# A change to a kernel

A Trainium2 kernel in raw Bass. Each change is traced through the code before it is run; then its result is given, and at the end why.

## The inputs

The reference program's inputs, by name, type and shape:

~~~text
x: float32 [32, 64, 512]
ctx_4096: float32 [32, 64, 512]
mask_1x1xSxS2_ff0: float32 [1, 1, 64, 64]
g_xattn: float32 [1]
g_ffn: float32 [1]
L0_xattn_Wq: float32 [4096, 512]
L0_xattn_Wk: float32 [1024, 512]
L0_xattn_Wv: float32 [1024, 512]
L0_xattn_Wo: float32 [512, 4096]
L0_xattn_q_norm_w: float32 [128]
L0_xattn_k_norm_w: float32 [128]
L0_ffn_gate_w: float32 [16, 512]
L0_ffn_w_gate_up: float32 [16, 256, 512]
L0_ffn_w_down: float32 [16, 512, 128]
L0_ffn_shared_w_gate_up: float32 [1024, 512]
L0_ffn_shared_w_down: float32 [512, 512]
~~~

## The kernel

This version passes the check below. Parts that the changes do not touch are left out, as marked.

~~~python
from contextlib import ExitStack
import numpy as np
import concourse.bass as bass
from concourse import mybir
F32 = mybir.dt.float32
F32R = mybir.dt.float32r
BF16 = mybir.dt.bfloat16
I32 = mybir.dt.int32
U32 = mybir.dt.uint32
ALU = mybir.AluOpType
ACT = mybir.ActivationFunctionType
AX = mybir.AxisListType.X
P = 128
B, S, D = 32, 64, 512
T = B * S
KD = D // P
H, KVH, HD = 32, 8, 128
HG = H // KVH
NT = T // P
CT = 2 * P
NC = T // CT
CB = CT // S
STEPS = KVH * NC
E, EI = 16, 128
SI = 512
NB = (2 * T + E * (P - 1)) // P
PAIRS = (NB - 3) // 2
EPS = 1e-5
LN2_GROUPS = ((0, 8), (8, 14), (14, 16))
KV_PIECES = ((0, 1024), (1024, 2048), (2048, 4096), (4096, 6144), (6144, 8192))
def build(nc, x, ctxT, wk, wv, w_att, w_shd, mask, g_x, g_f, q_w, k_w, gate, w_gu, w_dn, out):
    kbuf = nc.dram_tensor("kbuf", [STEPS, P, CT], F32, kind="Internal").ap()
    vbuf = nc.dram_tensor("vbuf", [STEPS, P, CT], F32, kind="Internal").ap()
    h2buf = nc.dram_tensor("h2buf", [T, D], F32, kind="Internal").ap()
    ybuf = nc.dram_tensor("ybuf", [NB * P, D], F32, kind="Internal").ap()
    slotbuf = nc.dram_tensor("slotbuf", [NB * P, 1], I32, kind="Internal").ap()
# ... lines 37 to 40 left out
    with ExitStack() as ctx:
        def sb(name, shape, dt=F32, stack=ctx):
            return stack.enter_context(nc.sbuf_tensor(name, shape, dt))
        def sem(name):
            return ctx.enter_context(nc.semaphore(name))
        ident = sb("ident", [P, P])
# ... lines 47 to 66 left out
        with ExitStack() as a:
            W = [[sb(f"w{p}{'hl'[q]}", [P, 4096], F32R, a) for q in range(2)] for p in range(2)]
# ... lines 69 to 153 left out
        PS = [ctx.enter_context(nc.psum_tensor(f"ps{q}", [P, 512], F32)) for q in range(8)]
# ... lines 155 to 165 left out
        w0_in, w_hi, w_lo, acc_zero = sem("w0_in"), sem("w_hi"), sem("w_lo"), sem("acc_zero")
        wr_in, kt_in, vt_in = sem("wr_in"), sem("kt_in"), sem("vt_in")
        q_done, q_copy, q_sq, ss_done, q_var, q_rt = (
            sem("q_done"), sem("q_copy"), sem("q_sq"), sem("ss_done"), sem("q_var"), sem("q_rt"))
# ... lines 170 to 172 left out
        ss_turned, v_split, pT_hi = sem("ss_turned"), sem("v_split"), sem("pT_hi")
        pT_done, pT_evac, pv_done, a_hi, a_lo, o_done, acc_done = (
            sem("pT_done"), sem("pT_evac"), sem("pv_done"), sem("a_hi"), sem("a_lo"), sem("o_done"),
            sem("acc_done"))
# ... lines 177 to 201 left out
        def _(sp):
# ... lines 203 to 205 left out
            for z, (c0, c1) in enumerate(KV_PIECES):
                if z == 3:
                    sp.dma_start(xt[0][:], x[0]).then_inc(x_in, 16)
                src = (wk, wv)[c0 // 4096][:, c0 % 4096:c0 % 4096 + c1 - c0]
                sp.dma_start(accf[:, c0:c1], src).then_inc(kvw_in[z], 16)
            sp.dma_start(qkw[:, 0:1], q_w).then_inc(setup_in, 16)
            sp.dma_start(qkw[:, 1:2], k_w).then_inc(setup_in, 16)
# ... lines 213 to 240 left out
            sp.dma_start(graw[:], gate).then_inc(g_in, 16)
            def next_loads(i, x_tiles=None):
                sp.wait_ge(s_done, i + 1)
                sp.dma_start(kt[:].rearrange("p b t -> p (b t)"), kbuf[i + 1]).then_inc(kt_in, 16)
                sp.wait_ge(v_split, 2 * i + 2)
                sp.dma_start(vt[:].rearrange("p b t -> p (b t)"), vbuf[i + 1]).then_inc(vt_in, 16)
                if x_tiles is not None:
                    x_tiles()
                sp.wait_ge(w_hi, i + 8)
                sp.wait_ge(w_lo, i + 8)
                sp.dma_start(wraw[:], w_att[i + NC]).then_inc(wr_in, 16)
# ... lines 252 to 258 left out
                def x_tiles():
                    for q in range(2):
                        sp.wait_ge(x1_done, 2 * t + 1 + q)
                        sp.dma_start(xt3[q][:], x[2 * t + 2 + q]).then_inc(x3_in[q], 16)
# ... lines 263 to 287 left out
            def load_gate_up(c, done=wgu_in):
                sp.wait_ge(gu_done, 8 * c + 8)
                sp.dma_start(wgu[:, bass.ds(4 * c, 4), :],
                             w_gu[bass.ds(4 * c, 4)].rearrange("e p n -> p e n")).then_inc(done, 16)
# ... lines 292 to 296 left out
            def store_block(b, q):
                sp.wait_ge(ye_ok, b + 3)
                sp.dma_start(y_t[b], ye[q][:]).then_inc(y_st[q], 16)
# ... lines 300 to 310 left out
        def _(pool):
            pool.memset(mhalf[:], -0.5).then_inc(pool_const, 1)
            pool.memset(ident[:], 0.0).then_inc(ident_ok, 1)
            pool.wait_ge(ident_ok, 1)
            pool.affine_select(out=ident[:], in_=ident[:], compare_op=ALU.not_equal, fill=1.0, base=0,
# ... lines 316 to 335 left out
            pool.wait_ge(kvw_lo, len(KV_PIECES))
            pool.memset(accf[:, 4096:8192], 0.0).then_inc(acc_zero, 1)
            pool.wait_ge(hT_lo, NT)
            pool.wait_ge(v_stored, 16 * NT + 16)
            pool.wait_ge(k_stored, 16 * NT + 16)
            pool.memset(ones32[:], 1.0).then_inc(acc_zero, 1)
            for t in (ah, al):
                pool.memset(t[:, 1].rearrange("p h b s -> p (h b s)").bitcast(F32), 0.0).then_inc(acc_zero, 1)
            def inverse_root(j):
                pool.wait_ge(q_var, j + 1)
                pool.tensor_tensor(qr[:], qv[:], mhalf[:, 0:8], ALU.pow).then_inc(q_rt, 1)
            def split_v(j):
                pool.wait_ge(vt_in, 16 * j + 16)
                pool.wait_ge(pv_done, 2 * j + 2)
                pool.sem_inc(pool_mark, 1)
                pool.tensor_copy(vhl[0][:], vt[:]).then_inc(v_split, 1)
                pool.wait_ge(v_split, 2 * j + 1)
                pool.tensor_tensor(vhl[1][:], vt[:], vhl[0][:], ALU.subtract).then_inc(v_split, 1)
# ... lines 354 to 356 left out
            pool.wait_ge(w_lo, 8)
            pool.memset(accf[:, 0:4096], 0.0).then_inc(acc_zero, 1)
            with pool.Fori(1, STEPS) as j:
                inverse_root(j)
# ... lines 361 to 364 left out
            pool.wait_ge(shd_hi, 1)
            pool.wait_ge(o_done, 2 * STEPS + 1)
            pool.tensor_tensor(W[1][0][:, 2048:4096], draw[:], W[1][0][:, 0:2048], ALU.subtract).then_inc(shd_lo, 1)
            pool.wait_ge(slot_ok, 1)
            pool.wait_ge(zero_st, 16)
            for s in range(2):
                for n in range(NT):
                    pool.indirect_dma_start(slotbuf, bass.IndirectOffsetOnAxis(sli[:, s, n:n + 1], 0),
                                            tok[:, n:n + 1], None).then_inc(scat, 16)
            pool.wait_ge(sidx_ok, 1)
            for q in range(4):
                pool.wait_ge(h2_stored[q], 16 * (NT // 4) + 16)
            def gather_block(b, q):
                pool.wait_ge(xgT_done, b + 1)
                pool.tensor_copy(icur[q][:], sidx[:, bass.ds(b, 1)]).then_inc(ic_ok, 1)
                pool.wait_ge(ic_ok, b + 1)
                pool.sem_inc(pool_mark, 1)
                pool.indirect_dma_start(xg[q][:], None, h2buf,
                                        bass.IndirectOffsetOnAxis(icur[q][:, 0:1], 0)).then_inc(xg_in[q], 16)
# ... lines 384 to 395 left out
        def group_of(n):
            return 1 + sum(n >= n1 for n0, n1 in LN2_GROUPS)
        def h2_ready(n):
            if n < 4:
                return h2_done, n + 1
            return (h2_done, 5 + (n - 5) // 2) if n % 2 else (h2_act, 1 + (n - 4) // 2)
        def pv_view(bp, b2):
            return PS[4 + b2][:, bp * 256:(bp + 1) * 256].rearrange("p (h s) -> p h s", s=S)
        def split_product(pe, dst, l_hi, l_lo, r_hi, r_lo, first, last):
            pe.matmul(dst, l_hi, r_lo, start=first, stop=False)
            pe.matmul(dst, l_lo, r_hi, start=False, stop=False)
            return pe.matmul(dst, l_hi, r_hi, start=False, stop=last)
        @block.tensor
        def _(pe):
# ... lines 410 to 413 left out
            def kv_half(j, cp, tt):
                for k in range(KD):
                    if j == 0 and k % 2 == 0:
                        pe.wait_ge(kvw_lo, k // 2 + 1)
                    w = slice((j % 2) * 2048 + k * 512, (j % 2) * 2048 + (k + 1) * 512)
                    ts = slice(tt * P, (tt + 1) * P)
                    mm = split_product(pe, PS[j][:], c_hi[cp][:, k, ts], c_lo[cp][:, k, ts],
                                       W[j // 2][0][:, w], W[j // 2][1][:, w], k == 0, k == KD - 1)
                return mm
            with pe.Fori(0, NC // 2) as m:
                for cp in range(2):
                    for tt in range(2):
# ... lines 426 to 443 left out
                        for j in range(2):
# ... lines 445 to 448 left out
                            mm.then_inc(kT_done, 1)
            def q_head(hp, h, chunk, w):
                for k in range(KD):
                    c0 = k * 512 + (2 * hp + h) * P
                    hc = [hT[:, bass.ds(chunk, 1), x_, k, :].rearrange("p a t -> p (a t)") for x_ in range(2)]
                    mm = split_product(pe, PS[hp][:, h * CT:(h + 1) * CT], w[0][:, c0:c0 + P],
                                       w[1][:, c0:c0 + P], hc[0], hc[1], k == 0, k == KD - 1)
                return mm
            def scores(j):
                pe.wait_ge(q_copy, 2 * j + 2)
                pe.wait_ge(kt_in, 16 * j + 16)
                for hp in range(2):
                    for b in range(CB):
                        for h in range(2):
                            mm = pe.matmul(PS[3][h * S:(h + 1) * S, (CB * hp + b) * S:(CB * hp + b + 1) * S],
                                           qs[:, hp, b, h], kt[:, b, :], start=True, stop=True)
                mm.then_inc(s_done, 1)
            def q_sums(j):
                pe.wait_ge(q_sq, 2 * j + 2)
                squares = sq[:].rearrange("p a b h s -> p (a b) (h s)")
                for r in range(4):
                    rows = slice(32 * r, 32 * r + 32)
                    mm = pe.matmul(PS[2][rows, 0:256], ones32[:], squares[:, :, rows], start=True, stop=True)
                mm.then_inc(ss_done, 1)
            def project_out(bp, w_o, heads):
                for h in heads:
                    c0 = 2048 + h * 512
                    lh, ll = (t[:, bp, h].rearrange("p b s -> p (b s)") for t in (ah, al))
                    mm = split_product(pe, PS[6 + bp][:], lh, ll, w_o[0][:, c0:c0 + 512],
                                       w_o[1][:, c0:c0 + 512], h == 0, h == HG - 1)
                if heads[-1] == HG - 1:
                    mm.then_inc(o_done, 1)
            def transpose_probs(i):
                for m in range(4):
                    if m % 2 == 0:
                        pe.wait_ge(p_ready, 2 * i + 1 + m // 2)
                    src = pb[:, CB * (m // 2) + 2 * (m % 2):CB * (m // 2) + 2 * (m % 2) + 2, :]
                    mm = pe.transpose(PS[2 + m % 2][:, m // 2 * P:(m // 2 + 1) * P], src.rearrange("p b s -> p (b s)"), ident[:])
                mm.then_inc(pT_done, 1)
            def probs_v(i):
                pe.wait_ge(v_split, 2 * i + 2)
                pe.wait_ge(a_hi, 4 * i + 4)
                pe.wait_ge(a_lo, 4 * i + 4)
                for bp in range(2):
                    pe.wait_ge(pT_hi, 2 * i + 1 + bp)
                    pe.wait_ge(pT_evac, 2 * i + 1 + bp)
                    for z, (v_part, p_part) in enumerate(((0, 1), (1, 0), (0, 0))):
                        for b2 in range(2):
                            rows = slice(b2 * S, (b2 + 1) * S)
                            mm = pe.matmul(PS[4 + b2][:, bp * 256:(bp + 1) * 256], vhl[v_part][rows, bp, :],
                                           pt[p_part][rows, bp, :], start=(z == 0), stop=(z == 2))
                            if bp == 1 and z == 2:
                                mm.then_inc(pv_done, 1)
            def step(i, chunk_q, w_q, w_o, w_before, q_ready, o_ready):
                if q_ready is not None:
                    pe.wait_ge(w_lo, q_ready)
                pe.wait_ge(q_sq, 2 * i + 1)
                q_head(0, 0, chunk_q, w_q)
                q_head(0, 1, chunk_q, w_q).then_inc(q_done, 1)
                pe.wait_ge(q_sq, 2 * i + 2)
                q_head(1, 0, chunk_q, w_q)
                transpose_probs(i)
                q_head(1, 1, chunk_q, w_q).then_inc(q_done, 1)
                probs_v(i)
                scores(i + 1)
                q_sums(i + 1)
                pe.wait_ge(acc_done, 2 * i + 1)
                project_out(1, w_before, (0, 1, 2, 3))
                pe.wait_ge(w_lo, o_ready)
                pe.wait_ge(a_hi, 4 * i + 6)
                pe.wait_ge(a_lo, 4 * i + 6)
                pe.wait_ge(acc_done, 2 * i + 2)
                project_out(0, w_o, (0, 1, 2, 3))
            pe.wait_ge(w_lo, 4)
            for hp in range(2):
                q_head(hp, 0, 0, W[0])
                q_head(hp, 1, 0, W[0]).then_inc(q_done, 1)
            scores(0)
            pe.wait_ge(acc_zero, 4)
            q_sums(0)
            def group(i0, p, last=False):
                step(i0, 1, W[p], W[p], W[1 - p], None, i0 + 8)
                with pe.Fori(0, NC - 2) as t:
                    step(i0 + 1 + t, t + 2, W[p], W[p], W[p], None, i0 + 8)
                if not last:
                    step(i0 + NC - 1, 0, W[1 - p], W[p], W[p], i0 + 12, i0 + 8)
            with pe.Fori(0, KVH // 2 - 1) as gg:
                for p in range(2):
                    group(2 * NC * gg + NC * p, p)
            group(STEPS - 2 * NC, 0)
            group(STEPS - NC, 1, last=True)
            pe.wait_ge(acc_done, 2 * STEPS - 1)
            pe.wait_ge(a_hi, 4 * STEPS)
            pe.wait_ge(a_lo, 4 * STEPS)
            project_out(1, W[1], (0, 1, 2, 3))
            transpose_probs(STEPS - 1)
            probs_v(STEPS - 1)
            pe.wait_ge(a_hi, 4 * STEPS + 2)
            pe.wait_ge(a_lo, 4 * STEPS + 2)
            pe.wait_ge(acc_done, 2 * STEPS)
            project_out(0, W[1], (0, 1, 2, 3))
            pe.wait_ge(a_hi, 4 * STEPS + 4)
            pe.wait_ge(a_lo, 4 * STEPS + 4)
            pe.wait_ge(acc_done, 2 * STEPS + 1)
            project_out(1, W[1], (0, 1, 2, 3))
            pe.wait_ge(g_lo_ok, 1)
            def transpose_h2(n):
                pe.wait_ge(*h2_ready(n))
                if n >= 4:
                    pe.wait_ge(h2T_lo, n - 3)
                for k in range(KD):
                    mm = pe.transpose(PS[n % 4][:, k * P:(k + 1) * P], h2[n % 4][:, k * P:(k + 1) * P], ident[:])
                mm.then_inc(h2T_done, 1)
            for n in range(4):
                transpose_h2(n)
            for c in range(4):
                if c < 3:
                    for n in range(4 * c + 4, 4 * c + 8):
                        transpose_h2(n)
                pe.wait_ge(h2T_hi, 4 * c + 4)
                pe.wait_ge(h2T_lo, 4 * c + 4)
                if c == 2:
                    pe.wait_ge(acc_done, 2 * STEPS + 3)
                for k in range(KD):
                    for x_ in (1, 0):
                        mm = pe.matmul(PS[4 + c][:], g_hl[:, k, :], hT[:, 2 * c:2 * c + 2, x_, k, :],
                                       start=(k == 0 and x_ == 1), stop=(k == KD - 1 and x_ == 0))
                mm.then_inc(lg_done, 1)
            def gate_up(c, it, halves=(0, 1)):
                if halves[0] == 0:
                    pe.wait_ge(act_f, 4 * c + it + 1)
                for u in halves:
                    for k in range(KD):
                        c0 = k * 2 * SI + u * SI + it * P
                        mm = split_product(pe, PS[2 * (it % 2) + u][:], W[0][0][:, c0:c0 + P],
                                           W[0][1][:, c0:c0 + P], hT[:, bass.ds(2 * c, 2), 0, k, :],
                                           hT[:, bass.ds(2 * c, 2), 1, k, :], k == 0, k == KD - 1)
                    mm.then_inc(gu_done, 1)
            def down(c, it):
                pe.wait_ge(act_lo, 4 * c + it + 1)
                for tl in range(4):
                    if it == 0:
                        pe.wait_ge(sh_done, 4 * c + tl + 1)
                    c0 = it * 512
                    mm = split_product(pe, PS[4 + tl][:], W[1][1][:, c0 + tl * P:c0 + (tl + 1) * P],
                                       W[1][1][:, 2048 + c0 + tl * P:2048 + c0 + (tl + 1) * P],
                                       W[1][0][:, c0:c0 + 512], W[1][0][:, 2048 + c0:2048 + c0 + 512],
                                       it == 0, it == 3)
                    if it == 3:
                        mm.then_inc(dn_done, 1)
            def shared(c):
                for it in range(3):
                    gate_up(c, it)
                down(c, 0)
                gate_up(c, 3)
                for it in range(1, 4):
                    down(c, it)
# ... lines 606 to 633 left out
            pe.wait_ge(sh_done, 16)
            pe.transpose(PS[7][:, 0:NB], srowf[:], ident[0:NB, 0:NB]).then_inc(srowT, 1)
            gate_up(3, 1)
            gate_up(3, 2)
            def expert_T(b, q):
                pe.wait_ge(xg_in[q], 8 * (b - q) + 16)
                for k in range(KD):
                    mm = pe.transpose(PS[q][:, k * P:(k + 1) * P], xg[q][:, k * P:(k + 1) * P], ident[:])
                mm.then_inc(xgT_done, 1)
            def expert_gate_up(b, q, e, ks):
                for k in ks:
                    mm = pe.matmul(PS[2 + q][:, 0:2 * EI], xgT[q][:, k, :],
                                   wgu[:, bass.ds(e, 1), k * 2 * EI:(k + 1) * 2 * EI].rearrange("p a n -> p (a n)"),
                                   start=(k == 0), stop=(k == KD - 1))
                if ks[-1] == KD - 1:
                    mm.then_inc(eg_done, 1)
            def expert_of(b, early=False):
                e = pe.value_load(ebi[0:1, bass.ds(b, 1)], min_val=0, max_val=E - 1)
                if early:
                    return e, pe.value_load(ebw[0:1, bass.ds(b, 1)], min_val=16, max_val=32)
                return e
            def expert_down(b, q):
                e = expert_of(b)
                pe.wait_ge(eT_evac, b + 1)
                pe.wait_ge(ye_ok, b + 1)
                pe.matmul(PS[5 + q][:], acteT[:], wdn[:, bass.ds(e, 1), :].rearrange("p a n -> p (a n)"),
                          start=True, stop=True).then_inc(ed_done, 1)
# ... lines 661 to 673 left out
            def expert_step(b, q, early=False):
# ... lines 675 to 682 left out
                pe.wait_ge(e_act, b + 1)
                pe.transpose(PS[4][:, 0:P], acte[:], ident[:]).then_inc(eT_done, 1)
                expert_gate_up(b + 1, 1 - q, e, (2, 3))
                expert_down(b, q)
# ... lines 687 to 694 left out
            pe.wait_ge(e_act, NB)
            pe.transpose(PS[4][:, 0:P], acte[:], ident[:]).then_inc(eT_done, 1)
            expert_down(NB - 1, 0)
            pe.wait_ge(ye_ok, NB + 2)
# ... lines 699 to 703 left out
        def _(act):
# ... lines 705 to 707 left out
            act.wait_ge(ctx_in, 16)
            act.copy(c_hi[0][:], craw[:]).then_inc(ctx_hi, 1)
            for z, (c0, c1) in enumerate(KV_PIECES):
                act.wait_ge(kvw_in[z], 16)
                act.copy(W[c0 // 4096][0][:, c0 % 4096:c0 % 4096 + c1 - c0], accf[:, c0:c1]).then_inc(kvw_hi, 1)
            act.wait_ge(setup_in, 96)
            act.activation(tg[:], gcol[:], ACT.Tanh).then_inc(const_act, 1)
            act.wait_ge(const_dve, 1)
            def split_first(slices):
                for z in slices:
                    act.copy(W[0][0][:, z * 512:(z + 1) * 512], accf[:, z * 512:(z + 1) * 512]).then_inc(w_hi, 1)
            def kv_tile(c, n, cp, tt, n_last=False):
                if tt == 1:
                    act.wait_ge(ctx_in, 16 * c + 32)
                    act.copy(c_hi[1 - cp][:], craw[:]).then_inc(ctx_hi, 1)
                for j in range(2):
                    act.wait_ge(k_done, 2 * n + 1 + j)
# ... lines 725 to 731 left out
                for j in range(2):
                    act.wait_ge(v_done, 2 * n + 1 + j)
                    act.copy(vo[:, j * 512:(j + 1) * 512], PS[2 + j][:]).then_inc(v_evac, 1)
                act.wait_ge(hT_done, n + 1)
                act.copy(hT[:, bass.ds(c, 1), 0, :, tt * P:(tt + 1) * P].rearrange("p a k t -> p (a k) t"),
# ... lines 737 to 752 left out
            def q_out(hp, j):
                act.wait_ge(q_done, 2 * j + 1 + hp)
                act.copy(qs[:, hp], q_view(hp)).then_inc(q_copy, 1)
            def squares(hp, j):
                act.wait_ge(ss_done, j + 1)
                act.activation(sq[:, hp], q_view(hp), ACT.Square).then_inc(q_sq, 1)
            def exps(j):
                for hp in range(2):
                    act.wait_ge(s_sub, 2 * j + 1 + hp)
                    act.activation(pb[:, CB * hp:CB * hp + CB, :], pb[:, CB * hp:CB * hp + CB, :], ACT.Exp).then_inc(
                        s_exp, 1)
            for hp in range(2):
                q_out(hp, 0)
                squares(hp, 0)
            split_first(range(4, 8))
            exps(0)
            def probs_hi(i):
                act.wait_ge(pT_done, i + 1)
                for bp in range(2):
                    act.copy(pt[0][:, bp, :], PS[2 + bp][:, 0:HG * S]).then_inc(pT_hi, 1)
            def a_hi_tile(i, bp):
                if bp == 1:
                    act.wait_ge(o_done, 2 * i + 1)
                    act.wait_ge(a_lo, 4 * i + 6)
                for b2 in range(2):
                    act.wait_ge(pv_done, 2 * i + 3 + b2)
                    act.copy(ah[:, bp, :, b2, :], pv_view(bp, b2)).then_inc(a_hi, 1)
            def split_slice(i, w, sl):
                act.wait_ge(wr_in, 16 * i + 16)
                act.copy(w[0][:, bass.ds(sl * 512, 512)] if not isinstance(sl, int) else
                         w[0][:, sl * 512:(sl + 1) * 512], wraw[:]).then_inc(w_hi, 1)
            def act_step(i, w, sl):
                act.wait_ge(s_done, i + 1)
                q_out(0, i + 1)
                squares(0, i + 1)
                probs_hi(i)
                q_out(1, i + 1)
                squares(1, i + 1)
                a_hi_tile(i, 0)
                a_hi_tile(i, 1)
                split_slice(i, w, sl)
                exps(i + 1)
            with act.Fori(0, KVH // 2 - 1) as gg:
                for p in range(2):
                    i0 = 2 * NC * gg + NC * p
                    with act.Fori(0, NC) as t:
                        act_step(i0 + t, W[1 - p], t)
            act.wait_ge(g_in, 16)
            act.wait_ge(const_dve, 2)
            act.copy(g_hl[:, :, 0:E], graw[:].rearrange("p (k e) -> p k e", k=KD)).then_inc(g_hi_ok, 1)
            for p in range(2):
                i0 = STEPS - 2 * NC + NC * p
# ... lines 805 to 810 left out
            act.wait_ge(shd_in, 16)
            act.copy(W[1][0][:, 0:2048], draw[:]).then_inc(shd_hi, 1)
            for n in range(NT):
                act.wait_ge(h2T_done, n + 1)
# ... lines 815 to 822 left out
            for c in range(4):
                act.wait_ge(lg_done, c + 1)
                act.copy(lgT[:, c * 512:(c + 1) * 512], PS[4 + c][0:E, :]).then_inc(lg_evac, 1)
                act.copy(lgT2[:, c * 512:(c + 1) * 512], PS[4 + c][2 * E:3 * E, :]).then_inc(lg_evac, 1)
            def xT_out(b, q):
                act.wait_ge(xgT_done, b + 3)
                act.copy(xgT[q][:].rearrange("p k t -> p (k t)"), PS[q][:]).then_inc(xgT_evac, 1)
            def silu_split(c, first=False):
                for it in range(4):
# ... lines 832 to 840 left out
                    act.wait_ge(act_f, 4 * c + it + 3)
                    act.copy(W[1][1][:, it * 512:(it + 1) * 512], aft[0][:]).then_inc(act_hi, 1)
            silu_split(0, first=True)
            with act.Fori(1, 3) as c:
                silu_split(c)
            silu_split(3)
            def silu(b, q):
                act.wait_ge(eg_done, b + 1)
                act.activation(sge[:], PS[2 + q][:, 0:EI], ACT.Silu).then_inc(e_sil, 1)
            xT_out(1, 1)
            silu(0, 0)
            def act_block(b, q):
                if not isinstance(b, int) or b + 2 < NB:
                    act.wait_ge(eg_done, b + 1)
                    xT_out(b + 2, q)
                act.wait_ge(e_act, b + 1)
                silu(b + 1, 1 - q)
# ... lines 858 to 863 left out
        def _(dve):
# ... lines 865 to 879 left out
            def rest_first(slices):
                for z in slices:
                    dve.wait_ge(w_hi, z + 1)
                    cs = slice(z * 512, (z + 1) * 512)
                    dve.tensor_tensor(W[0][1][:, cs], accf[:, cs], W[0][0][:, cs], ALU.subtract).then_inc(w_lo, 1)
            def kv_tile(c, n, cp, tt, n_last=False):
# ... lines 886 to 890 left out
                dve.wait_ge(ln_mv, n + 1)
                dve.tensor_scalar(ve1[:], mv1[:, 1:2], EPS, None, ALU.add).then_inc(ln_var, 1)
                if tt == 1:
                    dve.wait_ge(ctx_hi, c + 2)
# ... lines 895 to 922 left out
            for n in range(NT - 4, NT):
                kv_tile(n // 2, n, n // 2 % 2, n % 2, n_last=(n == NT - 1))
            def add_out(count, bp, tile):
                dve.wait_ge(o_done, count)
                dst = accf[:, bass.ds(tile * D, D)] if not isinstance(tile, int) else \
                    accf[:, tile * D:(tile + 1) * D]
                dve.tensor_tensor(dst, PS[6 + bp][:], dst, ALU.add).then_inc(acc_done, 1)
            def a_rest(i, bp):
                for b2 in range(2):
                    dve.wait_ge(a_hi, 4 * i + 5 + 2 * bp + b2)
                    dve.tensor_tensor(al[:, bp, :, b2, :], pv_view(bp, b2), ah[:, bp, :, b2, :],
                                      ALU.subtract).then_inc(a_lo, 1)
            def softmax(j, *meanwhile):
                per_row = lambda t: t[:].unsqueeze(2).to_broadcast([P, 8, S])
                dve.wait_ge(ss_done, j + 2)
                dve.transpose(sst[:].rearrange("p b r -> p (b r)"), PS[2][:, 0:256]).then_inc(ss_turned, 1)
                dve.wait_ge(ss_turned, j + 1)
                dve.tensor_scalar(qv[:], sst[:, :, 0], HD * EPS, None, ALU.add).then_inc(q_var, 1)
                half = lambda t, hp: t[:, CB * hp:CB * hp + CB, :]
                half_row = lambda t, hp: t[:, CB * hp:CB * hp + CB].unsqueeze(2).to_broadcast([P, CB, S])
                if meanwhile:
                    meanwhile[0]()
                dve.wait_ge(q_rt, j + 1)
                dve.wait_ge(s_done, j + 1)
                dve.tensor_tensor(pb[:], PS[3][:].rearrange("p (b s) -> p b s", s=S), per_row(qr),
                                  ALU.mult).then_inc(s_scaled, 1)
                dve.wait_ge(s_scaled, j + 1)
                dve.tensor_tensor(pb[:], pb[:], maskb[:].unsqueeze(1).to_broadcast([P, 8, S]),
                                  ALU.add).then_inc(s_masked, 1)
                dve.wait_ge(s_masked, j + 1)
                dve.tensor_reduce(mx[:], pb[:], AX, ALU.max).then_inc(s_max, 1)
                dve.wait_ge(s_max, j + 1)
                for hp in range(2):
                    dve.tensor_tensor(half(pb, hp), half(pb, hp), half_row(mx, hp), ALU.subtract).then_inc(s_sub, 1)
                if meanwhile:
                    meanwhile[1]()
                dve.wait_ge(s_exp, 2 * j + 2)
                dve.tensor_reduce(sm[:], pb[:], AX, ALU.add).then_inc(s_sum, 1)
                dve.wait_ge(s_sum, j + 1)
                dve.reciprocal(rc[:], sm[:]).then_inc(s_rcp, 1)
                dve.wait_ge(s_rcp, j + 1)
                for hp in range(2):
                    dve.tensor_tensor(half(pb, hp), half(pb, hp), half_row(rc, hp), ALU.mult).then_inc(p_ready, 1)
            def probs_lo(i):
                for bp in range(2):
                    dve.wait_ge(pT_hi, 2 * i + 1 + bp)
                    dve.tensor_tensor(pt[1][:, bp, :], PS[2 + bp][:, 0:HG * S], pt[0][:, bp, :],
                                      ALU.subtract).then_inc(pT_evac, 1)
            def slice_lo(i, w, sl):
                dve.wait_ge(w_hi, i + 9)
                ws = bass.ds(sl * 512, 512) if not isinstance(sl, int) else slice(sl * 512, (sl + 1) * 512)
                dve.tensor_tensor(w[1][:, ws], wraw[:], w[0][:, ws], ALU.subtract).then_inc(w_lo, 1)
            def residual(n, b):
                row = acc[:, n, :] if isinstance(n, int) else acc[:, bass.ds(n, 1), :].rearrange("p a d -> p (a d)")
                st = st3[:, n, :] if isinstance(n, int) else st3[:, bass.ds(n, 1), :].rearrange("p a d -> p (a d)")
                dve.wait_ge(x3_in[b], 8 * (n - b) + 16)
                dve.scalar_tensor_tensor(out=row, in0=row, scalar=tg[:, 0:1], in1=xt3[b][:],
                                         op0=ALU.mult, op1=ALU.add).then_inc(x1_done, 1)
                dve.wait_ge(x1_done, n + 1)
                dve.bn_stats(st, row).then_inc(st_done, 1)
            def dve_step(i, w, sl, tile, tile_before, complete=(None, None)):
                probs_lo(i)
                if complete[0] is not None:
                    residual(complete[0], 1)
                a_rest(i, 0)
                if complete[1] is not None:
                    residual(complete[1], 0)
                def while_root():
                    add_out(2 * i + 1, 1, tile_before)
                    a_rest(i, 1)
                softmax(i + 1, while_root, lambda: add_out(2 * i + 2, 0, tile))
                slice_lo(i, w, sl)
            dve.wait_ge(v_stored, 16 * NT + 16)
            dve.wait_ge(k_stored, 16 * NT + 16)
            softmax(0, lambda: rest_first(range(4, 8)), lambda: None)
            dve.wait_ge(pool_const, 10)
            dve.tensor_copy(trib[:], tri[:]).then_inc(tri_ok, 1)
            dve.memset(g_hl[:].rearrange("p k e -> p (k e)").bitcast(F32), 0.0).then_inc(const_dve, 1)
            dve.wait_ge(acc_zero, 5)
            def group(i0, p):
                dve_step(i0, W[1 - p], 0, 0, NT - 1)
                with dve.Fori(0, NC - 2) as t:
                    dve_step(i0 + 1 + t, W[1 - p], t + 1, 2 * t + 2, 2 * t + 1)
                dve_step(i0 + NC - 1, W[1 - p], NC - 1, NT - 2, NT - 3)
            with dve.Fori(0, KVH // 2 - 1) as gg:
                for p in range(2):
                    group(2 * NC * gg + NC * p, p)
            dve.wait_ge(g_hi_ok, 1)
            dve.wait_ge(const_dve, 2)
            dve.tensor_tensor(g_hl[:, :, 2 * E:3 * E], graw[:].rearrange("p (k e) -> p k e", k=KD), g_hl[:, :, 0:E],
                              ALU.subtract).then_inc(g_lo_ok, 1)
            group(STEPS - 2 * NC, 0)
            i0 = STEPS - NC
            dve_step(i0, W[0], 0, 0, NT - 1)
            dve.wait_ge(const_act, 1)
            dve_step(i0 + 1, W[0], 1, 2, 1, (None, 0))
            with dve.Fori(0, NC - 3) as t:
                dve_step(i0 + 2 + t, W[0], t + 2, 2 * t + 4, 2 * t + 3, (2 * t + 1, 2 * t + 2))
            def statistics(z):
                n0, n1 = LN2_GROUPS[z]
                for n in range(n0, n1):
                    dve.wait_ge(st_done, n + 1)
                    dve.bn_aggr(mv3[:, n, :], st3[:, n, :]).then_inc(mv_done, 1)
                dve.wait_ge(mv_done, n1)
                dve.tensor_scalar(ve3[:, n0:n1], mv3[:, n0:n1, 1], EPS, None, ALU.add).then_inc(var3, 1)
            def normalise(n):
                dve.wait_ge(rt3, group_of(n))
                if n >= 4:
                    dve.wait_ge(h2_stored[n % 4], 16 * (n // 4) + 16)
                dve.tensor_scalar(h2[n % 4][:], acc[:, n, :], mv3[:, n, 0:1], rs3[:, n:n + 1], ALU.subtract,
                                  ALU.mult).then_inc(h2_done, 1)
            def shift(z):
                ts = slice(*LN2_GROUPS[z])
                dve.wait_ge(rt3, z + 1)
                dve.scalar_tensor_tensor(out=nb3[:, ts], in0=mv3[:, ts, 0], scalar=-1.0, in1=rs3[:, ts],
                                         op0=ALU.mult, op1=ALU.mult).then_inc(nb_ok, 1)
            def h2T_rest(n):
                dve.wait_ge(h2T_hi, n + 1)
                part = [hT[:, n // 2, x_, :, (n % 2) * P:(n % 2 + 1) * P] for x_ in range(2)]
                dve.tensor_tensor(part[1], PS[n % 4][:].rearrange("p (k t) -> p k t", k=KD), part[0],
                                  ALU.subtract).then_inc(h2T_lo, 1)
            i = STEPS - 1
            add_out(2 * i + 1, 1, 13)
            probs_lo(i)
            statistics(0)
            a_rest(i, 0)
            a_rest(i, 1)
            residual(11, 1)
            residual(12, 0)
            for n in range(4):
                normalise(n)
            shift(0)
            dve.wait_ge(acc_done, 2 * i + 3)
            residual(13, 1)
            statistics(1)
            slice_lo(i, W[0], NC - 1)
            add_out(2 * i + 2, 0, 14)
            dve.wait_ge(acc_done, 2 * i + 4)
            residual(14, 0)
            add_out(2 * i + 3, 1, 15)
            shift(1)
            for n in range(4):
                h2T_rest(n)
                if n % 2:
                    normalise(n + 4)
            dve.wait_ge(acc_done, 2 * i + 5)
            residual(15, 1)
            statistics(2)
            for n in range(4, NT):
                h2T_rest(n)
                if n % 2 and n + 4 < NT:
                    normalise(n + 4)
                if n == 6:
                    shift(2)
            def shared_in(c, it):
                dve.wait_ge(sil, 4 * c + it + 1)
                dve.wait_ge(gu_done, 8 * c + 2 * it + 2)
                if not (isinstance(c, int) and c == 0 and it == 0):
                    dve.wait_ge(act_lo, 4 * c + it)
                dve.tensor_tensor(aft[0][:], PS[2 * (it % 2) + 1][:], sgt[0][:], ALU.mult).then_inc(act_f, 1)
                dve.wait_ge(act_f, 4 * c + it + 3)
                dve.wait_ge(act_hi, 4 * c + it + 1)
                dve.tensor_tensor(W[1][1][:, 2048 + it * 512:2048 + (it + 1) * 512], aft[0][:],
                                  W[1][1][:, it * 512:(it + 1) * 512], ALU.subtract).then_inc(act_lo, 1)
            def shared_out(c):
                for tl in range(4):
                    dve.wait_ge(dn_done, 4 * c + tl + 1)
                    n = 4 * c + tl
                    dst = accf[:, n * D:(n + 1) * D] if isinstance(n, int) else accf[:, bass.ds(n * D, D)]
                    dve.scalar_tensor_tensor(out=dst, in0=PS[4 + tl][:], scalar=tg[:, 1:2], in1=dst,
                                             op0=ALU.mult, op1=ALU.add).then_inc(sh_done, 1)
            def shared(c):
                for it in range(4):
                    shared_in(c, it)
                shared_out(c)
            links = [0]
            def link(ins):
                links[0] += 1
                ins.then_inc(rt_dve, 1)
                dve.wait_ge(rt_dve, links[0])
# ... lines 1103 to 1133 left out
            dve.tensor_copy(ra[:].rearrange("p n e -> p (n e)"), PS[5][:, 0:NT * E]).then_inc(rank_out, 1)
            dve.tensor_scalar(stb[:], PS[6][:, 0:E], 1.0 / P, None, ALU.mult).then_inc(rank_out, 1)
            shared_in(0, 2)
            dve.wait_ge(rank_out, 2)
# ... lines 1138 to 1167 left out
            def gated(b, q):
                dve.wait_ge(e_sil, b + 1)
                dve.tensor_tensor(acte[:], PS[2 + q][:, EI:2 * EI], sge[:], ALU.mult).then_inc(e_act, 1)
            gated(0, 0)
            def dve_block(b, q):
                dve.wait_ge(eT_done, b + 1)
                dve.tensor_copy(acteT[:], PS[4][:, 0:P]).then_inc(eT_evac, 1)
                if not isinstance(b, int) or b + 1 < NB:
                    gated(b + 1, 1 - q)
                dve.wait_ge(ed_done, b + 1)
                dve.wait_ge(y_st[q], 8 * (b - q) + 16)
                dve.tensor_copy(ye[q][:], PS[5 + q][:]).then_inc(ye_ok, 1)
# ... lines 1180 to 1202 left out
def kernel(**inputs):
# ... lines 1204 to 1207 left out
    pt = np.ascontiguousarray
    def by_k(w):
        return w.reshape(w.shape[0], KD, P).transpose(2, 1, 0)
    def halves(w):
        return pt(by_k(w).reshape(P, KD, 2, 512).transpose(0, 2, 1, 3).reshape(P, 4096))
# ... lines 1213 to 1234 left out
    aps = {k: nc.dram_tensor(f"in_{k}", v.shape, mybir.dt.from_np(v.dtype), kind="ExternalInput").ap()
           for k, v in arrays.items()}
    out = nc.dram_tensor("out_0", (NT, P, D), F32, kind="ExternalOutput").ap()
# ... lines 1238 to 1241 left out
~~~

## The check

Each version is built for the chip and then run in the instruction-level simulator with its race detector on. The run must end, and the outputs must be finite and agree with the reference within bounds. A version can fail by a data race, a semaphore race, a deadlock, NaN or inf, wrong values, a read of memory that it has not written, or a refusal by the build. The simulator fills memory that was never written with NaN and refuses most reads of bytes that still belong to an earlier tile. The race detector takes semaphore waits and drains, with what follows from them, as order. Queue order serves between TensorE's matmuls and transposes, except in the row-tile case below; on another engine it does not order a compute instruction's write after an earlier compute instruction's read, whatever the distance. It also counts as data races, when nothing orders them, two engines on one PSUM bank and 32-partition quadrant, reads included; two matmuls from different row tiles of one tiling mode into one bank and quadrant; and two Pool instructions in which different Q7 cores both read or both write the same 16 partitions, the cores being counted from each operand's start partition. A wait on an engine's compute instruction covers its earlier compute instructions. Most reads of SBUF or PSUM bytes last written under another tensor's name are refused, padding included.

## Change 1, to the kernel above

~~~diff
--- before.py
+++ after.py
@@ -340,7 +340,7 @@
             pool.wait_ge(k_stored, 16 * NT + 16)
             pool.memset(ones32[:], 1.0).then_inc(acc_zero, 1)
             for t in (ah, al):
-                pool.memset(t[:, 1].rearrange("p h b s -> p (h b s)").bitcast(F32), 0.0).then_inc(acc_zero, 1)
+                pool.memset(t[:].rearrange("p a h b s -> p (a h b s)").bitcast(F32), 0.0).then_inc(acc_zero, 1)
             def inverse_root(j):
                 pool.wait_ge(q_var, j + 1)
                 pool.tensor_tensor(qr[:], qv[:], mhalf[:, 0:8], ALU.pow).then_inc(q_rt, 1)
@@ -483,7 +483,8 @@
                     if m % 2 == 0:
                         pe.wait_ge(p_ready, 2 * i + 1 + m // 2)
                     src = pb[:, CB * (m // 2) + 2 * (m % 2):CB * (m // 2) + 2 * (m % 2) + 2, :]
-                    mm = pe.transpose(PS[2 + m % 2][:, m // 2 * P:(m // 2 + 1) * P], src.rearrange("p b s -> p (b s)"), ident[:])
+                    c0 = m % 2 * HG * S + m // 2 * P
+                    mm = pe.transpose(PS[0][:, c0:c0 + P], src.rearrange("p b s -> p (b s)"), ident[:])
                 mm.then_inc(pT_done, 1)
             def probs_v(i):
                 pe.wait_ge(v_split, 2 * i + 2)
@@ -499,7 +500,12 @@
                                            pt[p_part][rows, bp, :], start=(z == 0), stop=(z == 2))
                             if bp == 1 and z == 2:
                                 mm.then_inc(pv_done, 1)
-            def step(i, chunk_q, w_q, w_o, w_before, q_ready, o_ready):
+            def project_tile(i, bp, w_o):
+                pe.wait_ge(a_hi, 4 * i + 6 + 2 * bp)
+                pe.wait_ge(a_lo, 4 * i + 6 + 2 * bp)
+                pe.wait_ge(acc_done, 2 * i + 3 + bp)
+                project_out(bp, w_o, (0, 1, 2, 3))
+            def step(i, chunk_q, w_q, w_o, q_ready, o_ready):
                 if q_ready is not None:
                     pe.wait_ge(w_lo, q_ready)
                 pe.wait_ge(q_sq, 2 * i + 1)
@@ -507,18 +513,15 @@
                 q_head(0, 1, chunk_q, w_q).then_inc(q_done, 1)
                 pe.wait_ge(q_sq, 2 * i + 2)
                 q_head(1, 0, chunk_q, w_q)
+                q_head(1, 1, chunk_q, w_q).then_inc(q_done, 1)
+                pe.wait_ge(q_sq, 2 * i + 3)
                 transpose_probs(i)
-                q_head(1, 1, chunk_q, w_q).then_inc(q_done, 1)
-                probs_v(i)
                 scores(i + 1)
                 q_sums(i + 1)
-                pe.wait_ge(acc_done, 2 * i + 1)
-                project_out(1, w_before, (0, 1, 2, 3))
                 pe.wait_ge(w_lo, o_ready)
-                pe.wait_ge(a_hi, 4 * i + 6)
-                pe.wait_ge(a_lo, 4 * i + 6)
-                pe.wait_ge(acc_done, 2 * i + 2)
-                project_out(0, w_o, (0, 1, 2, 3))
+                for bp in range(2):
+                    project_tile(i - 1, bp, w_o)
+                probs_v(i)
             pe.wait_ge(w_lo, 4)
             for hp in range(2):
                 q_head(hp, 0, 0, W[0])
@@ -527,30 +530,22 @@
             pe.wait_ge(acc_zero, 4)
             q_sums(0)
             def group(i0, p, last=False):
-                step(i0, 1, W[p], W[p], W[1 - p], None, i0 + 8)
+                step(i0, 1, W[p], W[1 - p], None, i0 + 8)
                 with pe.Fori(0, NC - 2) as t:
-                    step(i0 + 1 + t, t + 2, W[p], W[p], W[p], None, i0 + 8)
+                    step(i0 + 1 + t, t + 2, W[p], W[p], None, i0 + 8)
                 if not last:
-                    step(i0 + NC - 1, 0, W[1 - p], W[p], W[p], i0 + 12, i0 + 8)
+                    step(i0 + NC - 1, 0, W[1 - p], W[p], i0 + 12, i0 + 8)
             with pe.Fori(0, KVH // 2 - 1) as gg:
                 for p in range(2):
                     group(2 * NC * gg + NC * p, p)
             group(STEPS - 2 * NC, 0)
             group(STEPS - NC, 1, last=True)
-            pe.wait_ge(acc_done, 2 * STEPS - 1)
-            pe.wait_ge(a_hi, 4 * STEPS)
-            pe.wait_ge(a_lo, 4 * STEPS)
-            project_out(1, W[1], (0, 1, 2, 3))
+            project_tile(STEPS - 2, 0, W[1])
             transpose_probs(STEPS - 1)
+            project_tile(STEPS - 2, 1, W[1])
             probs_v(STEPS - 1)
-            pe.wait_ge(a_hi, 4 * STEPS + 2)
-            pe.wait_ge(a_lo, 4 * STEPS + 2)
-            pe.wait_ge(acc_done, 2 * STEPS)
-            project_out(0, W[1], (0, 1, 2, 3))
-            pe.wait_ge(a_hi, 4 * STEPS + 4)
-            pe.wait_ge(a_lo, 4 * STEPS + 4)
-            pe.wait_ge(acc_done, 2 * STEPS + 1)
-            project_out(1, W[1], (0, 1, 2, 3))
+            project_tile(STEPS - 1, 0, W[1])
+            project_tile(STEPS - 1, 1, W[1])
             pe.wait_ge(g_lo_ok, 1)
             def transpose_h2(n):
                 pe.wait_ge(*h2_ready(n))
@@ -568,7 +563,7 @@
                 pe.wait_ge(h2T_hi, 4 * c + 4)
                 pe.wait_ge(h2T_lo, 4 * c + 4)
                 if c == 2:
-                    pe.wait_ge(acc_done, 2 * STEPS + 3)
+                    pe.wait_ge(acc_done, 2 * STEPS + 4)
                 for k in range(KD):
                     for x_ in (1, 0):
                         mm = pe.matmul(PS[4 + c][:], g_hl[:, k, :], hT[:, 2 * c:2 * c + 2, x_, k, :],
@@ -769,11 +764,9 @@
             def probs_hi(i):
                 act.wait_ge(pT_done, i + 1)
                 for bp in range(2):
-                    act.copy(pt[0][:, bp, :], PS[2 + bp][:, 0:HG * S]).then_inc(pT_hi, 1)
+                    act.copy(pt[0][:, bp, :], PS[0][:, bp * HG * S:(bp + 1) * HG * S]).then_inc(pT_hi, 1)
             def a_hi_tile(i, bp):
-                if bp == 1:
-                    act.wait_ge(o_done, 2 * i + 1)
-                    act.wait_ge(a_lo, 4 * i + 6)
+                act.wait_ge(o_done, 2 * i + 1 + bp)
                 for b2 in range(2):
                     act.wait_ge(pv_done, 2 * i + 3 + b2)
                     act.copy(ah[:, bp, :, b2, :], pv_view(bp, b2)).then_inc(a_hi, 1)
@@ -785,13 +778,13 @@
                 act.wait_ge(s_done, i + 1)
                 q_out(0, i + 1)
                 squares(0, i + 1)
-                probs_hi(i)
                 q_out(1, i + 1)
                 squares(1, i + 1)
+                probs_hi(i)
+                split_slice(i, w, sl)
+                exps(i + 1)
                 a_hi_tile(i, 0)
                 a_hi_tile(i, 1)
-                split_slice(i, w, sl)
-                exps(i + 1)
             with act.Fori(0, KVH // 2 - 1) as gg:
                 for p in range(2):
                     i0 = 2 * NC * gg + NC * p
@@ -966,7 +959,7 @@
             def probs_lo(i):
                 for bp in range(2):
                     dve.wait_ge(pT_hi, 2 * i + 1 + bp)
-                    dve.tensor_tensor(pt[1][:, bp, :], PS[2 + bp][:, 0:HG * S], pt[0][:, bp, :],
+                    dve.tensor_tensor(pt[1][:, bp, :], PS[0][:, bp * HG * S:(bp + 1) * HG * S], pt[0][:, bp, :],
                                       ALU.subtract).then_inc(pT_evac, 1)
             def slice_lo(i, w, sl):
                 dve.wait_ge(w_hi, i + 9)
@@ -980,18 +973,16 @@
                                          op0=ALU.mult, op1=ALU.add).then_inc(x1_done, 1)
                 dve.wait_ge(x1_done, n + 1)
                 dve.bn_stats(st, row).then_inc(st_done, 1)
-            def dve_step(i, w, sl, tile, tile_before, complete=(None, None)):
-                probs_lo(i)
-                if complete[0] is not None:
-                    residual(complete[0], 1)
+            def dve_step(i, w, sl, tile, complete=None):
+                softmax(i + 1, lambda: probs_lo(i), lambda: add_out(2 * i + 1, 0, tile))
+                slice_lo(i, w, sl)
+                add_out(2 * i + 2, 1, tile + 1)
                 a_rest(i, 0)
-                if complete[1] is not None:
-                    residual(complete[1], 0)
-                def while_root():
-                    add_out(2 * i + 1, 1, tile_before)
-                    a_rest(i, 1)
-                softmax(i + 1, while_root, lambda: add_out(2 * i + 2, 0, tile))
-                slice_lo(i, w, sl)
+                a_rest(i, 1)
+                if complete is not None:
+                    dve.wait_ge(acc_done, 2 * i + 4)
+                    for q in range(2):
+                        residual(complete + q, q)
             dve.wait_ge(v_stored, 16 * NT + 16)
             dve.wait_ge(k_stored, 16 * NT + 16)
             softmax(0, lambda: rest_first(range(4, 8)), lambda: None)
@@ -1000,10 +991,9 @@
             dve.memset(g_hl[:].rearrange("p k e -> p (k e)").bitcast(F32), 0.0).then_inc(const_dve, 1)
             dve.wait_ge(acc_zero, 5)
             def group(i0, p):
-                dve_step(i0, W[1 - p], 0, 0, NT - 1)
-                with dve.Fori(0, NC - 2) as t:
-                    dve_step(i0 + 1 + t, W[1 - p], t + 1, 2 * t + 2, 2 * t + 1)
-                dve_step(i0 + NC - 1, W[1 - p], NC - 1, NT - 2, NT - 3)
+                dve_step(i0, W[1 - p], 0, NT - 2)
+                with dve.Fori(0, NC - 1) as t:
+                    dve_step(i0 + 1 + t, W[1 - p], t + 1, 2 * t)
             with dve.Fori(0, KVH // 2 - 1) as gg:
                 for p in range(2):
                     group(2 * NC * gg + NC * p, p)
@@ -1013,11 +1003,10 @@
                               ALU.subtract).then_inc(g_lo_ok, 1)
             group(STEPS - 2 * NC, 0)
             i0 = STEPS - NC
-            dve_step(i0, W[0], 0, 0, NT - 1)
+            dve_step(i0, W[0], 0, NT - 2)
             dve.wait_ge(const_act, 1)
-            dve_step(i0 + 1, W[0], 1, 2, 1, (None, 0))
-            with dve.Fori(0, NC - 3) as t:
-                dve_step(i0 + 2 + t, W[0], t + 2, 2 * t + 4, 2 * t + 3, (2 * t + 1, 2 * t + 2))
+            with dve.Fori(0, NC - 2) as t:
+                dve_step(i0 + 1 + t, W[0], t + 1, 2 * t, 2 * t)
             def statistics(z):
                 n0, n1 = LN2_GROUPS[z]
                 for n in range(n0, n1):
@@ -1042,30 +1031,33 @@
                 dve.tensor_tensor(part[1], PS[n % 4][:].rearrange("p (k t) -> p k t", k=KD), part[0],
                                   ALU.subtract).then_inc(h2T_lo, 1)
             i = STEPS - 1
-            add_out(2 * i + 1, 1, 13)
+            statistics(0)
+            add_out(2 * i + 1, 0, 12)
             probs_lo(i)
-            statistics(0)
+            for n in range(2):
+                normalise(n)
+            dve.wait_ge(acc_done, 2 * i + 3)
+            residual(12, 0)
+            add_out(2 * i + 2, 1, 13)
             a_rest(i, 0)
             a_rest(i, 1)
-            residual(11, 1)
-            residual(12, 0)
-            for n in range(4):
+            for n in range(2, 4):
                 normalise(n)
             shift(0)
-            dve.wait_ge(acc_done, 2 * i + 3)
+            dve.wait_ge(acc_done, 2 * i + 4)
             residual(13, 1)
             statistics(1)
             slice_lo(i, W[0], NC - 1)
-            add_out(2 * i + 2, 0, 14)
-            dve.wait_ge(acc_done, 2 * i + 4)
+            add_out(2 * i + 3, 0, 14)
+            dve.wait_ge(acc_done, 2 * i + 5)
             residual(14, 0)
-            add_out(2 * i + 3, 1, 15)
             shift(1)
+            add_out(2 * i + 4, 1, 15)
             for n in range(4):
                 h2T_rest(n)
                 if n % 2:
                     normalise(n + 4)
-            dve.wait_ge(acc_done, 2 * i + 5)
+            dve.wait_ge(acc_done, 2 * i + 6)
             residual(15, 1)
             statistics(2)
             for n in range(4, NT):
~~~

### Trace

1. Hunks in order.
- Pool: the memsets of `ah` and `al` now cover both `bp` halves, with the same two `acc_zero` increments.
- `transpose_probs`: output moves from PS[2]/PS[3] to PS[0], columns `m % 2 * 256 + m // 2 * 128`.
- `project_tile` is new; `step` drops `w_before`, adds `q_sq >= 2i+3`, projects tiles of step i-1 and puts `probs_v(i)` last.
- `group` and the PE tail follow that; the `c == 2` wait becomes `2 * STEPS + 4`.
- Act: `probs_hi` reads PS[0]; `a_hi_tile` waits `o_done >= 2i+1+bp`; `act_step` is reordered.
- DVE: `probs_lo` reads PS[0]; `dve_step`, the groups and the tail are reordered, with tiles and counts shifted.

2. Memset hunk. Does anything else write `ah`/`al` near it? The first printed writers are `a_hi_tile(0, 0)` and `a_rest(0, 0)`. `a_hi_tile` now waits `o_done >= 1`, which PE reaches only after `pe.wait_ge(acc_zero, 4)`, later in its stream than the memsets' order requires: `ones32` and the two memsets are Pool instructions in sequence. DVE also has `dve.wait_ge(acc_zero, 5)`. The extra half is needed because `project_tile(-1, 0)` reads `ah[:, 0]`; zeros there give a zero product. The exact split of the five increments is accf high, ones32, ah, al, accf low, so 4 covers both memsets in Pool order. Closed.

3. Counts of `acc_done`. The old tail waited 2i+3 after the (2i+1)th add, so two increments come from left-out setup lines. New step i: `project_tile(i - 1, 0)` waits 2(i-1)+3 = 2i+1, and the previous add from PS[6] is number 2i-1, which brings the count to 2i+1. For bp 1 it waits 2i+2, and add number 2i supplies it. For i = 0 it waits 1 and 2, met by the setup. At the end there are 2*STEPS+2 adds, count 2*STEPS+4, and the `c == 2` wait matches. Consistent.

4. Counts of `a_hi`/`a_lo`. `a_rest(i, bp)` waits `4 * i + 5 + 2 * bp + b2`, so four come from before step 0. `project_tile(-1, 0)` waits 2 and bp 1 waits 4: met. At i = 1, `project_tile(0, 0)` waits 6, which is the two copies of `a_hi_tile(0, 0)`. `probs_v(1)` waits 8, all four of step 0, so PS[4] and PS[5] are evacuated. These agree.

5. Can PE, Act and DVE wait in a circle? Trip i = 0. PE issues the four heads; `q_sq >= 3` needs `squares(0, 1)`, which needs `q_done` 3 and `ss_done` 2, supplied by `q_sums(0)` and one earlier increment. Transposes, `scores(1)` (needs `q_copy` 4) and `q_sums(1)` follow. DVE in `softmax(1)` gets `ss_done` 3, runs `probs_lo(0)` after `pT_hi`, then the scores, `add_out(1, 0, ..)` on `o_done` 1, then `s_exp`. Act runs `probs_hi(0)`, `split_slice`, `exps(1)` after `s_sub`, then `a_hi_tile` on `o_done` 1 and 2 and on `pv_done`. PE's `probs_v(0)` needs only `pT_hi` and `pT_evac` of 2. No cycle among the printed lines.

6. PS[0] as the transposes' target. Who last read it? `q_out(0, i + 1)` copies it and `squares(0, i + 1)` reads it; `pe.wait_ge(q_sq, 2 * i + 3)` covers both, since Act's later instruction covers its earlier one. Next writer: `q_head(0, 0)` of step i+1, which comes after `probs_v(i)` on PE with `pT_hi` and `pT_evac` at 2i+2. PE against the readers closes on those waits. Four fp32 transposes write disjoint 128-column ranges of one bank and accumulate nothing.

7. The two readers of PS[0] against each other. Act issues, in `probs_hi(i)`, one wait on `pT_done` and then two copies: `act.copy(pt[0][:, bp, :], PS[0][:, bp * HG * S:(bp + 1) * HG * S]).then_inc(pT_hi, 1)` for bp 0 and bp 1. DVE issues `dve.wait_ge(pT_hi, 2 * i + 1 + bp)` and a subtract whose first input is the same slice of PS[0]. At i = 0: `pT_hi` reaches 1 when Act's bp 0 copy completes. DVE's bp 0 subtract may then read PS[0] columns 0 to 255. Act's bp 1 copy reads PS[0] columns 256 to 511 with no wait between it and the bp 0 copy.
Is there an order? DVE's bp 0 wait stops at 1, so it does not follow Act's second copy, which gives 2. Act waits on nothing that DVE's subtract raises (`pT_evac` is waited on by PE only). So the two reads are unordered. Both are on 128 partitions of the bank PS[0], 512 fp32 wide and therefore one 2 KiB bank.

8. Do two reads at different columns count? The Trainium skill's PSUM page says two engines on one bank and 32-partition quadrant at once raise `PSUM_COLLISION`, ScalarE read against VectorE read included, disjoint columns included, and that colliding readers mostly get wrong data. Before the change bp 0 was in PS[2] and bp 1 in PS[3], so the same one-tile lag put the engines on different banks. Now both tiles share one. The check counts this as a data race. It recurs at every step, a middle one such as i = 20 (`pT_hi` 41 against 42) and the last, where the tail calls `probs_lo(STEPS - 1)`.
The DVE order inside `softmax` does not help: `probs_lo` runs as `meanwhile[0]`, after `q_var`, and nothing there waits on Act's bp 1 copy.

9. Remaining places. Weights: `project_tile` reads `W[1][0][:, 2048:4096]`. The unchanged Pool line `pool.wait_ge(o_done, 2 * STEPS + 1)` precedes a write of those columns. Old `o_done` ended at 2*STEPS+1; now it ends at 2*STEPS+2, the last one being `project_tile(STEPS - 1, 1, W[1])`. So by this wait alone Pool's write may run while PE still reads `W[1][0]` for the last tile. The Pool wait printed above it, `shd_hi`, comes from an Act copy; printed Act waits reach only `o_done` 2*STEPS, and lines 361 to 364 and 805 to 810 are left out. On the printed lines this is a second race, late in the run.

10. DVE tiles. Step i0 of a group adds into tiles NT-2 and NT-1 (the previous group's last), then 2t and 2t+1; at the very first step a zero product lands there. In the last group `residual(2t + q, q)` follows `acc_done >= 2i+4`, which is 2 + 2i+2 adds, both tiles of that step. The tail's 2i+3 to 2i+6 run one by one in the same way. Nothing wrong here.

11. Softmax's data. `pb` is overwritten by `softmax(i + 1)` after `s_done` i+2, which PE raises after the transposes read `pb`. PS[3] is rewritten by `scores(i + 1)` after `p_ready` of step i, past DVE's read. Both hold.

12. Weighing. No build rule is broken by the new operands, and no cycle or uninitialised read was found. Step 7's conflict, Act's bp 1 copy and DVE's bp 0 subtract on bank PS[0], has no ordering wait on any schedule and arises from the first attention step. The stale `o_done` count of step 9, unless a left-out line orders Pool's write, is of the same class but met much later. The forecast is a data race, reported as a PSUM bank conflict between Act and DVE.

Verdict before the run: it fails with a data race (chance of passing: 3 in 100).

### Result

The version failed with a data race.

~~~text
PsumBankConflict: PSUM bank conflict (core 0): DVE READ(ps0) and the earlier Activation READ(ps0) both use PSUM bank 0, partitions 0-31, and nothing orders them: the earlier instruction is Activation instruction #147 and engine DVE is only synchronized with Activation instructions through #146.
Prior Instruction I-4866 : ACT TensorCopy out=[dt.float32r@pth_set+256:[[512, 128], [1, 256]]] in=[dt.float32@ps0_set+256:[[512, 128], [1, 256]]]  update:S[pT_hi]++1
Current Instruction I-5680 : DVE TensorTensor wait:S[pT_hi]>=R[DVE_tmp_5677] out=[dt.float32r@ptl_set:[[512, 128], [1, 256]]] in=[dt.float32@ps0_set:[[512, 128], [1, 256]], dt.float32r@pth_set:[[512, 128], [1, 256]]] op=AluOpType.subtract  update:S[pT_evac]++1
~~~

## Trying a fix

Step 7 found this: `ps0_set+256` is Act #147, the bp 1 copy; DVE is synchronized through #146. DVE must wait for both copies. Likewise the deleted `a_lo` wait guarded PS[4] between Act's bp 1 copy and `a_rest(i, 0)`; Pool's `o_done` must count 2 * STEPS + 2.

~~~diff
--- before.py
+++ after.py
@@ -364,5 +364,5 @@
                 pool.tensor_tensor(rs3[:, n0:n1], ve3[:, n0:n1], mhalf[:, 0:n1 - n0], ALU.pow).then_inc(rt3, 1)
             pool.wait_ge(shd_hi, 1)
-            pool.wait_ge(o_done, 2 * STEPS + 1)
+            pool.wait_ge(o_done, 2 * STEPS + 2)
             pool.tensor_tensor(W[1][0][:, 2048:4096], draw[:], W[1][0][:, 0:2048], ALU.subtract).then_inc(shd_lo, 1)
             pool.wait_ge(slot_ok, 1)
@@ -768,4 +768,6 @@
             def a_hi_tile(i, bp):
                 act.wait_ge(o_done, 2 * i + 1 + bp)
+                if bp == 1:
+                    act.wait_ge(a_lo, 4 * i + 6)
                 for b2 in range(2):
                     act.wait_ge(pv_done, 2 * i + 3 + b2)
@@ -958,6 +960,6 @@
                     dve.tensor_tensor(half(pb, hp), half(pb, hp), half_row(rc, hp), ALU.mult).then_inc(p_ready, 1)
             def probs_lo(i):
+                dve.wait_ge(pT_hi, 2 * i + 2)
                 for bp in range(2):
-                    dve.wait_ge(pT_hi, 2 * i + 1 + bp)
                     dve.tensor_tensor(pt[1][:, bp, :], PS[0][:, bp * HG * S:(bp + 1) * HG * S], pt[0][:, bp, :],
                                       ALU.subtract).then_inc(pT_evac, 1)
~~~

DVE now reads PS[0] after both Act copies, and Act returns to PS[4] only after both bp 0 subtractions. Neither wait closes a circle: Act's copies need only `pT_done`, and `a_rest(i, 0)` needs only Act's bp 0 copies and `o_done` 2i+2, raised before `probs_v(i)`. PE reaches 2 * STEPS + 2 exactly. The remaining risk is the left-out SP and Act lines, whose counts or buffer reuse may still suit the old order. Chance of passing: 77 in 100.

The patched version passed the check.

The pass confirms that the bank conflict is gone, in the simulator only, as the patched version was not run on a chip. The patch cures it, giving up the overlap of DVE's bp 0 work with Act's bp 1 copies. No run tested the `a_lo` and `o_done` hunks alone. "must count" is unproven: left-out lines may order Pool's write. "needs only" is false: `softmax(i + 1)` and `slice_lo` precede `a_rest(i, 0)`, adding `s_exp` and `w_hi` waits among others. Act's copies likewise stand behind the waits of `act_step`, `q_out` and `squares`.

## Why change 1 failed

The rule stands in the check, which counts ScalarE and VectorE reads in one bank and quadrant as a data race when nothing orders them, and in the Trainium skill's PSUM page: such reads must not overlap, disjoint columns included. Before the change, separate banks made the lag safe. On a chip, colliding reads may return wrong data; whether these reads overlap in time is not shown. Inside `softmax(i + 1)` DVE reaches the subtract only after `q_sums(i + 1)`, a transpose and an add; in the tail, `probs_lo(STEPS - 1)` follows `add_out(2 * i + 1, 0, 12)` with none of these between.

The trace in hindsight. Steps 7 and 8 decided it. Step 5's "needs only" is too narrow: `probs_v(0)` also waits for `v_split` 2 and for `a_hi` and `a_lo` 4. There is a gap: step 1 passes over the deleted `act.wait_ge(a_lo, 4 * i + 6)`, and step 4 checks the counts and PE's waits but not Act against DVE, so the conflict on `PS[4]` and `PS[5]` between `a_hi_tile(i, 1)` and `a_rest(i, 0)` was missed.

Step 9's count recounts correctly: 2(STEPS-1) + 4 = 2*STEPS+2, against Pool's wait of 2*STEPS+1. The patched version raises that wait, so its pass does not show whether the old count raced. The step rested on left-out lines, and a wait there may order the write; the doubt stays open.

To carry over. When a change moves two tiles into one PSUM bank, or deletes a wait between two engines that use one bank, check that every two accesses by different engines to one bank and quadrant are ordered, in either direction, whatever columns they touch.
